# A change to a kernel

A Trainium2 kernel in raw Bass. Each change is traced through the code before it is run; then its result is given, and at the end why.

## The inputs

From the reference program:

~~~python
kernel_name = 'mk_xattn_ffn_d4_seqx_r8_c213b9'
~~~

The reference program's inputs, by name, type and shape:

~~~text
x: float32 [32, 64, 128]
ctx_1024: float32 [32, 64, 128]
_lenS2: int32 [32]
mask_BxS2_bk0: bool [32, 64]
L0_xattn_igate_w: float32 [4, 384]
L0_xattn_igate_b: float32 [4]
L0_xattn_fgate_w: float32 [4, 384]
L0_xattn_fgate_b: float32 [4]
L0_xattn_out_w: float32 [128]
L0_ffn_router_w: float32 [8, 128]
L0_ffn_w1: float32 [8, 256, 128]
L0_ffn_b1: float32 [8, 256]
L0_ffn_w2: float32 [8, 128, 256]
L0_ffn_b2: float32 [8, 128]
L1_xattn_Wq: float32 [128, 1024]
L1_xattn_Wk: float32 [128, 1024]
L1_xattn_Wv: float32 [128, 1024]
L1_xattn_Wo: float32 [1024, 128]
L1_xattn_q_norm_w: float32 [64]
L1_xattn_k_norm_w: float32 [64]
L1_ffn_gate_w: float32 [8, 128]
L1_ffn_up_w: float32 [8, 128, 128]
L1_ffn_up_b: float32 [8, 128]
L1_ffn_down_w: float32 [8, 128, 128]
L1_ffn_down_b: float32 [8, 128]
L1_ffn_sh_up_w: float32 [128, 128]
L1_ffn_sh_up_b: float32 [128]
L1_ffn_sh_down_w: float32 [128, 128]
L1_ffn_sh_down_b: float32 [128]
L2_xattn_sa_wq: float32 [128, 1024]
L2_xattn_sa_wk: float32 [128, 1024]
L2_xattn_sa_wv: float32 [128, 1024]
L2_xattn_sa_wo: float32 [1024, 128]
L2_xattn_sa_bo: float32 [128]
L2_xattn_ca_wq: float32 [128, 1024]
L2_xattn_ca_wk: float32 [128, 1024]
L2_xattn_ca_wv: float32 [128, 1024]
L2_xattn_ca_wo: float32 [1024, 128]
L2_xattn_ca_bo: float32 [128]
L2_xattn_ln1_g: float32 [128]
L2_xattn_ln1_b: float32 [128]
L2_xattn_ln2_g: float32 [128]
L2_xattn_ln2_b: float32 [128]
L2_xattn_ln3_g: float32 [128]
L2_xattn_ln3_b: float32 [128]
L2_xattn_fc1_w: float32 [128, 512]
L2_xattn_fc1_b: float32 [512]
L2_xattn_fc2_w: float32 [512, 128]
L2_xattn_fc2_b: float32 [128]
L2_ffn_ternary_weight: int32 [128, 128]
L2_ffn_bias: float32 [128]
L2_ffn_act_scale: float32 []
L3_xattn_Wq: float32 [128, 128]
L3_xattn_bq: float32 [128]
L3_xattn_Wk: float32 [128, 128]
L3_xattn_bk: float32 [128]
L3_xattn_Wv: float32 [128, 128]
L3_xattn_bv: float32 [128]
L3_xattn_Wo: float32 [128, 128]
L3_xattn_bo: float32 [128]
L3_ffn_W_in: float32 [128, 512]
L3_ffn_b_in: float32 [512]
L3_ffn_W_out: float32 [512, 128]
L3_ffn_b_out: float32 [128]
~~~

## The kernel

This version passes the check below. Parts that the changes do not touch are left out, as marked.

~~~python
from contextlib import ExitStack
import concourse.bass as bass
from concourse import mybir
F32 = mybir.dt.float32
I32 = mybir.dt.int32
U32 = mybir.dt.uint32
U8 = mybir.dt.uint8
ALU = mybir.AluOpType
ACT = mybir.ActivationFunctionType
AX = mybir.AxisListType.X
ABSMAX = bass.bass_isa.ReduceOp.absmax
P = 128
B, S, D = 32, 64, 128
T = B * S
TILES = T // P
PAIRS = TILES // 2
PT = 2 * P
NEG = 3.0e38
# ... lines 19 to 37 left out
class Stage:
    def __init__(self, index, units, before, sems, reps=PAIRS, ring=6, shift=0, banks=None):
        self.index, self.units, self.reps, self.shift, self.banks = index, units, reps, shift, banks
# ... lines 41 to 45 left out
        self.ring = ring
    def bank(self, name):
        if self.banks:
            return self.banks[name]
        return (self.names.index(name) + self.shift) % self.ring
# ... lines 51 to 59 left out
    def emptied(self, p, name):
        return self._emptied(p, self.names.index(name), 0)
# ... lines 62 to 73 left out
def build_program(nc, wpack, x_in, ctxT_in, rows_in, moeb_in, lens_in, mask_in, tern_in, scale_in, out,
                  layers=8):
    es = ExitStack()
    with es:
# ... lines 78 to 91 left out
        ctxT_all = sb("ctxT_all", [P, T])
        tok_all = sb("tok_all", [P, TILES, D])
        neg_len = sb("neg_len", [P, T])
        neg_mask = sb("neg_mask", [P, T])
        rows = sb("rows", [P, len(ROWS), D])
        moeb = sb("moeb", [9, 2, D])
        ternw = sb("ternw", [P, D])
        ident = sb("ident", [P, P])
# ... lines 100 to 109 left out
        nhalf = sb("nhalf", [P, 32])
        euler = sb("euler", [P, 16])
        work = sb("work", [P, 12288])
        small = sb("small", [P, 512])
        iota8 = sb("iota8", [P, 16])
# ... lines 115 to 117 left out
        neg_hsel = sb("neg_hsel", [P, 4])
# ... lines 119 to 122 left out
        headmask = sb("headmask", [P, 16])
        headmask8 = sb("headmask8", [P, 8])
        causal = sb("causal", [P, S])
        restart = sb("restart", [P, PT])
        restart_neg = sb("restart_neg", [P, PT])
        iseq = sb("iseq", [P, S])
        lensf = sb("lensf", [P, B])
# ... lines 130 to 133 left out
        big = es.enter_context(nc.psum_tensor("banks", [P, 8, 512], F32))
        def bank(i):
            return big[:, i, :]
        ybank = bank(6)[:, 0:PT].rearrange("p (u d) -> p u d", u=2)
        xtbank = bank(7)[:, 0:PT]
        lens_i = work[:, 10944:10944 + B].bitcast(I32)
        mask_u8 = work[:, 11264:11264 + T // 4].bitcast(U8)
        tern_i = work[:, 11008:11008 + D].bitcast(I32)
        def row(name, n=2):
            i = ROWS.index(name)
            return rows[:, i:i + 1, :].to_broadcast([P, n, D])
# ... lines 145 to 151 left out
        rest_in = sem("rest_in")
        consts_made = sem("consts_made")
        ident_made = sem("ident_made")
        selectors_made = sem("selectors_made")
        converted = sem("converted")
# ... lines 157 to 161 left out
        xt_filled = sem("xt_filled")
        xt_stored = sem("xt_stored")
# ... lines 164 to 179 left out
        scans = [[(f"arg{p}", "a"), (f"qa{p}", "v"), (f"qb{p}", "v")] for p in range(PAIRS)]
# ... lines 181 to 198 left out
        moe0.body = stage(moe_units(False), PAIRS - 1)
# ... lines 200 to 206 left out
        att1.body = stage(scores4 + queries8 + [("sums", "a")] + turned4 + scaling8[0:4] + mixed4 + scaling8[4:8]
                          + values4, PAIRS - 1)
# ... lines 209 to 213 left out
        moe1.body = stage([("route", "v"), ("combT", "a")] + ups5 + spreads4, PAIRS - 1)
# ... lines 215 to 240 left out
        att3.body = stage([("o", "v")] + second2 + queries1 + turned3 + first2, PAIRS - 2, banks=banks3)
# ... lines 242 to 256 left out
        def norm_stats(v, src, held=main):
            st, mv, var, _ = held
# ... lines 259 to 264 left out
            v.reduce_sum(var, mv[:, :, 1:3], AX).then_inc(var_ready, 1)
        def norm_apply(v, src, dst, value, held=main):
            _, mv, _, rstd = held
# ... lines 268 to 284 left out
        def take_root_of(g, value, held):
            g.wait_ge(var_ready, value)
            _, _, var, rstd = held
            g.tensor_tensor(rstd, var, nhalf[:, 0:2], ALU.pow).then_inc(rstd_ready, 1)
# ... lines 289 to 307 left out
        def prev_pair(p):
            return p + (PAIRS - 1) if isinstance(p, int) else p + (PAIRS - 1)
# ... lines 310 to 316 left out
        lstm_rhs = work[:, 2048:3072].rearrange("p (f b h q) -> p f b h q", f=2, b=2, h=4)
        gate_rows = work[:, 6400:8480]
        lstm_ig, lstm_lf, lstm_cs, lstm_g, lstm_G, lstm_m = (
# ... lines 320 to 327 left out
        lstm_z, lstm_e = (work[64:P, 3328 + PT * k:3328 + PT * k + PT] for k in (1, 2))
        lstm_center = work[:, 10512:10640]
        lstm_ow = work[:, 10640:10640 + PT]
# ... lines 331 to 341 left out
        rows_taken = sem("rows_taken")
        abs_made = sem("abs_made")
        ln_made = sem("ln_made")
        g_made = sem("g_made")
        rhs_made = sem("rhs_made")
        m_made = sem("m_made")
# ... lines 348 to 350 left out
        ow_made = sem("ow_made")
# ... lines 352 to 356 left out
        squared = Handoff("lstm_squared", 1)
        hvar_made = Handoff("lstm_hvar_made", 1)
# ... lines 359 to 364 stand in the diff
                for t in range(4 * c, 4 * c + 4):
                    v.bn_stats(st16[:, t, :], x_all[:, t, :])
# ... lines 367 to 372 left out
            def apply(p):
# ... lines 374 to 376 left out
                for u in range(2):
                    t = 2 * p + u
                    ins = v.tensor_scalar(normed[p % 2][:, u, :], x_all[:, t, :], mv16[:, t, 0:1], rstd16[:, t:t + 1],
                                          ALU.subtract, ALU.mult)
# ... lines 381 to 393 left out
            def selectors():
                v.wait_ge(ident_made, 1)
                fold = small[0:64, 0:32]
                v.tensor_tensor(fold, ident[0:64, 0:32], ident[0:64, 32:64], ALU.add)
                v.tensor_tensor(qmask[:], quarter[:, 0:2], quarter[:, 2:4], ALU.add)
                v.drain()
                v.reduce_sum(tsel[0:64, :], fold.rearrange("p (t h) -> p t h", h=4), AX)
                v.reduce_sum(hsel[0:64, :], fold.rearrange("p (t h) -> p h t", h=4), AX)
                v.drain()
                v.tensor_scalar(neg_hsel[0:64, :], hsel[0:64, :], -1.0, None, ALU.mult)
                v.drain().then_inc(selectors_made, 1)
                v.scalar_tensor_tensor(out=lstm_center.rearrange("p (h e) -> p h e", h=4),
# ... lines 406 to 437 stand in the diff
            apply(1)
            gates_spread()
            apply(2)
            apply(3)
# ... lines 442 to 453 stand in the diff
            act.activation(lstm_z[:, here], gates_banks[f][64:P, 0:P], ACT.Identity, bias=w("gate_bias")[64:P, 1:2])
            act.activation(lstm_ig[:, here], gates_banks[f][0:64, 0:P], ACT.Identity, bias=w("gate_bias")[0:64, 0:1]) \
                .then_inc(rows_taken, 1)
        def logarithms_by(act, f):
            here = slice(P * f, P * f + P)
            act.wait_ge(abs_made, f + 1)
            act.activation(lstm_e[:, here], lstm_e[:, here], ACT.Exp, scale=-1.0)
            act.drain()
            act.activation(lstm_e[:, here], lstm_e[:, here], ACT.Ln, bias=1.0).then_inc(ln_made, 1)
# ... lines 463 to 472 left out
        def first_tensor(pe):
            def gates(p):
                pe.wait_ge(xt_stored, p + 2)
                for u in range(2):
                    f, t = (2 * p + u) // 8, (2 * p + u) % 8
                    for k in range(2):
                        ins = pe.matmul(gates_banks[f][:, 0:P], gate_rows[:, 1024 * k + P * t:1024 * k + P * t + P],
                                        (ctxT_all if k else xT_all)[:, PT * p + P * u:PT * p + P * u + P],
# ... lines 481 to 484 left out
            for p in range(PAIRS):
# ... lines 486 to 488 left out
                for u in range(2):
                    ins = pe.transpose(turn_banks[p % 2][:, u * P:(u + 1) * P], normed[p % 2][:, u, :], ident[:])
                ins.then_inc(xt_filled, 1)
                if p == 0:
                    pe.wait_ge(gates_merged, 1)
                    pe.wait_ge(ctx_in_done, 16)
                else:
                    gates(p - 1)
            gates(PAIRS - 1)
        def lstm_tensor(pe):
            s = lstm
            def values(p):
                if p:
                    pe.wait_ge(*v_taken.at(p - 1, 1))
                for u in range(2):
                    c = PT * p + P * u
                    ins = pe.matmul(v_bank[:, u * P:(u + 1) * P], ctxT_all[:, c:c + P], lstm_center, start=True,
                                    stop=True)
                ins.then_inc(v_filled.sem, 1)
            def products(p):
                pe.wait_ge(staged, p + 1)
                if p == 1:
                    pe.wait_ge(rows_taken, 2)
                for g, name in enumerate("ab"):
                    pe.wait_ge(*s.bank_free(0, f"q{name}{p}"))
                for u in range(2):
                    for b in range(2):
                        c = (2 * u + b) * S
                        for g, name in enumerate("ab"):
                            bk = bank(s.bank(f"q{name}{p}"))
                            ins = pe.matmul(bk[b * S:(b + 1) * S, u * P:(u + 1) * P],
                                            ctxT_all[g * S:(g + 1) * S, PT * p + c:PT * p + c + S],
# ... lines 521 to 524 left out
            def exponents(p):
# ... lines 526 to 529 left out
                for u in range(2):
                    t = 2 * p + u
                    for b in range(2):
                        ins = pe.matmul(bk[b * S:(b + 1) * S, u * PT:(u + 1) * PT], lstm_lhs[:, t, b * S:(b + 1) * S],
                                        lstm_rhs[:, t // 8, b, :, :], start=True, stop=True)
                ins.then_inc(banks_filled, 1)
            def heads(p):
                pe.wait_ge(*s.emptied(0, f"qb{p}"))
# ... lines 538 to 551 left out
            pe.wait_ge(rows_taken, 1)
            exponents(0)
            products(0)
            for p in range(PAIRS):
                if p in (0, 2):
                    f = p // 2
                    pe.wait_ge(m_made, f + 1)
                    pe.transpose(em_bank[:, 32 * f:32 * f + 32], lstm_m[0:32, P * f:P * f + P], ident[0:32, 0:32]) \
                        .then_inc(em_filled, 1)
                if p + 1 < PAIRS:
                    values(p + 1)
# ... lines 563 to 568 stand in the diff
            turn_normed(pe, g_of(lstm, PAIRS - 1))
        def lstm_scalar(act):
# ... lines 571 to 579 left out
            def queries(p):
                act.wait_ge(xt_stored, p + 2)
                act.wait_ge(inputs_used, p)
                for h in range(2):
                    act.activation(lstm_q[p % 2][:, h, :], cols(xT_all, p), ACT.Copy, scale=qmask[:, h:h + 1])
                act.drain().then_inc(staged, 1)
            def maxima(f):
                act.wait_ge(em_filled, f + 1)
                act.activation(lstm_em[:, 32 * f:32 * f + 32], em_bank[:, 32 * f:32 * f + 32], ACT.Exp, scale=-1.0) \
# ... lines 589 to 594 stand in the diff
                if p == 2:
                    maxima(1)
                if p + 1 < PAIRS:
                    values(p + 1)
                    if p >= 1:
                        act.wait_ge(*s.emptied(0, f"qb{p - 1}"))
                    decay(p + 1)
                if p + 2 < PAIRS:
                    queries(p + 2)
# ... lines 604 to 610 left out
                    store_turned(act, g_of(s, p) - 1, p - 2)
        def lstm_scalar_late(act):
# ... lines 613 to 621 stand in the diff
                    v.wait_ge(banks_filled, s.filled(0, f"q{name}{p}"))
                    own = [t[p % 2].rearrange("p (u k) -> p u k", u=2)[:, :, P * g:P * g + P] for t in (lstm_C, lstm_D)]
# ... lines 624 to 626 left out
            def sums(p):
# ... lines 628 to 636 left out
                v.reduce_sum(lstm_hs, lstm_s[p % 2], AX)
# ... lines 638 to 651 left out
                v.drain()
                norm_stats(v, pair(x_all, p))
# ... lines 654 to 687 stand in the diff
            residual(PAIRS - 1)
            opening[1](v)
            ending(PAIRS - 1)
        def lstm_pool(g):
            s = lstm
            def constants():
                g.affine_select(out=headmask[:], in_=headmask[:], compare_op=ALU.is_ge, fill=0.0, base=0,
                                pattern=[[-8, 16]], channel_multiplier=1)
                g.drain()
                g.affine_select(out=headmask[:], in_=headmask[:], compare_op=ALU.is_ge, fill=0.0, base=7,
                                pattern=[[8, 16]], channel_multiplier=-1)
                g.iota(ix[:].rearrange("p u e -> p (u e)").bitcast(I32), [[1, 16]], base=0, channel_multiplier=0)
                g.iota(xs[:, 0:S].bitcast(I32), [[1, S]], base=0, channel_multiplier=0)
                g.drain()
                g.tensor_copy(iota8[:], ix[:].rearrange("p u e -> p (u e)").bitcast(I32))
                g.tensor_copy(iseq[:], xs[:, 0:S].bitcast(I32))
                g.drain().then_inc(consts_made, 1)
            def queries(p):
                g.wait_ge(xt_stored, p + 2)
                if p >= 2:
                    g.wait_ge(inputs_used, p)
                g.tensor_tensor(lstm_q[p % 2], cols(xT_all, p)[:, None, :].to_broadcast([P, 2, PT]),
                                qmask[:, :, None].to_broadcast([P, 2, PT]), ALU.mult)
                g.drain().then_inc(staged, 1)
            def spread(p):
                f, t = p // 4, 2 * (p % 4)
                g.wait_ge(g_made, f + 1)
                g.tensor_tensor(lstm_lhs[0:32, 2 * p:2 * p + 2, :],
                                lstm_g[0:32, None, P * f:P * f + P].to_broadcast([32, 2, P]),
                                tsel[0:32, t:t + 2, None].to_broadcast([32, 2, P]), ALU.mult)
                g.drain().then_inc(lhs_made.sem, 1)
            def selectors(f, lo, hi):
                g.tensor_copy(lstm_lhs[64:128, 8 * f + lo:8 * f + hi, :].rearrange("p t (b k) -> p (t b) k", b=2),
                              ident[64:128, None, 64:128].to_broadcast([64, 2 * (hi - lo), S]))
# ... lines 722 to 725 left out
            g.wait_ge(selectors_made, 1)
            g.tensor_copy(lstm_rhs[64:128].rearrange("p f b h q -> p (f b h) q"),
                          causal[64:128, None, :].to_broadcast([64, 16, S]))
            g.drain()
            g.tensor_copy(lstm_rhs[0:32].rearrange("p f b h q -> p (f b) h q"),
                          hsel[0:32, None, :, None].to_broadcast([32, 4, 4, S]))
            g.drain()
# ... lines 733 to 744 stand in the diff
                g.wait_ge(*hvar_made.at(p, 1))
                g.tensor_tensor(lstm_hq, lstm_ht, nhalf[:, 0:8], ALU.pow).then_inc(hroot_made.sem, 1)
                if p >= 1:
                    take_root(g, s, p - 1, 1)
# ... lines 749 to 754 stand in the diff
        mx8 = small[:, 16:32].rearrange("p (u e) -> p u e", u=2)
        ds8 = small[:, 32:48].rearrange("p (u e) -> p u e", u=2)
# ... lines 757 to 765 left out
        def moe(s):
# ... lines 767 to 771 left out
            def tensor(pe):
                def first_free(ring, i, p, name):
                    if ring.names.index(name) < ring.ring:
                        if ring is s.last:
                            return s.body.last_in(ring.bank(name))
                        if isinstance(p, int):
                            return lstm.last_in(ring.bank(name))
                    return ring.bank_free(i, name)
                def part(ring, i, p):
                    g = g_of(s, p)
                    pe.wait_ge(staged, g + 1 - PAIRS)
                    for name in ring.names:
# ... lines 784 to 794 left out
                        elif name == "combT":
                            for u in range(2):
                                ins = pe.transpose(bk[0:8, u * P:(u + 1) * P], comb[:, u, 0:8], ident[:])
                        elif name.startswith("up"):
# ... lines 799 to 802 left out
                        else:
                            j = int(name[4:])
                            settle(pe)
                            pe.wait_ge(*ring.emptied(i, f"up{2 * j + 1}"))
# ... lines 807 to 820 left out
                        if name == "down3":
                            pe.wait_ge(*ring.emptied(i, "combT"))
# ... lines 823 to 832 left out
            def scalar(act):
                def part(ring, i, p):
                    for name in ring.names:
# ... lines 836 to 849 left out
                        if name == "up1" and ring is s.body and isinstance(p, int):
# ... lines 851 to 858 left out
            def sort(v, ring, i, p):
# ... lines 860 to 866 left out
                v.tensor_tensor(ds8, mx8, mx8[:, :, 0:1].to_broadcast([P, 2, 8]), ALU.subtract) \
# ... lines 868 to 872 left out
            def weigh(v, p):
# ... lines 874 to 880 left out
                for u in range(2):
                    v.tensor_scalar(comb[:, u, 0:8], iota8[:, 0:8], idxf[:, u, 0:1], wtop[:, u, 0:1],
                                    ALU.is_equal, ALU.mult)
                    v.tensor_scalar(comb2[:, u, :], iota8[:, 0:8], idxf[:, u, 1:2], wtop[:, u, 1:2],
# ... lines 885 to 887 left out
            def add_up(v, p):
                for u in range(2):
                    v.reduce_sum(xr[:, u, :], prod[:, u, :, :].rearrange("p e d -> p d e"), AX)
# ... lines 891 to 896 left out
                norm_stats(v, pair(x_all, p))
            def ending(v, p):
# ... lines 899 to 904 stand in the diff
                        if ring is s.last and prog[att1][4][2](v, name):
                            continue
# ... lines 907 to 913 left out
                        bk = bank(ring.bank(name)).rearrange("p (u e d) -> p u e d", u=2, e=2)
                        for u in range(2):
# ... lines 916 to 921 stand in the diff
                    sort(v, ring, i, p)
                    add_up(v, p - 1)
                    weigh(v, p)
# ... lines 925 to 930 stand in the diff
                step(s.last, 0, PAIRS - 1)
            opening = (lambda v: sort(v, s.body, 0, 0)), (lambda v: weigh(v, 0))
            closing = (lambda v: add_up(v, PAIRS - 1)), (lambda v: ending(v, PAIRS - 1))
            def pool(g, p):
                g.wait_ge(*asked.at(p, 1))
                g.tensor_tensor(es8, euler[:].rearrange("p (u e) -> p u e", u=2), ds8, ALU.pow).then_inc(given.sem, 1)
            return tensor, scalar, vector, pool, (None, None, None), opening, closing
        def moe_shared(s):
# ... lines 939 to 981 left out
            def tensor(pe, follow):
                def down(p, k, scaled):
                    if not isinstance(p, int) or p:
# ... lines 985 to 994 left out
                def part(ring, i, p, k, loop=False):
# ... lines 996 to 1012 left out
                    pe.wait_ge(*ring.emptied(i, "combT"))
# ... lines 1014 to 1032 left out
                    if ring is s.epi:
                        follow(pe)
                        pe.wait_ge(*ring.emptied(i, "up4"))
# ... lines 1036 to 1058 left out
            def vector_steps(v):
# ... lines 1060 to 1092 left out
                def scale(ring, i, k):
                    for g in range(4):
                        v.wait_ge(*ring.emptied(i, f"up{g}"))
# ... lines 1096 to 1104 left out
                def ending(p):
# ... lines 1106 to 1108 left out
                    v.tensor_tensor(pair(tok_all, p), xn[:], row("sa_bo"), ALU.add).then_inc(xn_ready, 1)
# ... lines 1110 to 1144 left out
            def pool(g, p):
                g.wait_ge(*asked.at(p, 1))
                g.tensor_tensor(es8, euler[:].rearrange("p (u e) -> p u e", u=2), ds8, ALU.pow).then_inc(given.sem, 1)
# ... lines 1148 to 1155 left out
        pT = work[:, 8192:10240].rearrange("p (u c t) -> p u c t", u=2, c=8)
# ... lines 1157 to 1159 left out
        def soft_in(v, s, i, p, u, neg, h):
            every = sm[:, u, :].rearrange("p (g k) -> p g k", k=S)
            if neg is not None:
# ... lines 1163 to 1169 left out
                v.reduce_max(mxs[:, u, :], every, AX)
                v.drain()
                v.tensor_tensor(every, every, mxs[:, u, :, None].to_broadcast([P, 16, S]), ALU.subtract) \
                    .then_inc(h["arg"].sem, 1)
                return
            for half in range(2):
                v.wait_ge(banks_filled, s.filled(i, f"s{u}{half}"))
                v.reduce_max(mxs[:, u, 8 * half:8 * half + 8],
                             bank(s.bank(f"s{u}{half}")).rearrange("p (g k) -> p g k", k=S), AX)
            v.drain()
            for half in range(2):
                v.tensor_tensor(every[:, 8 * half:8 * half + 8, :],
                                bank(s.bank(f"s{u}{half}")).rearrange("p (g k) -> p g k", k=S),
                                mxs[:, u, 8 * half:8 * half + 8, None].to_broadcast([P, 8, S]), ALU.subtract) \
# ... lines 1184 to 1188 left out
        def soft_out(v, p, u, h):
            every = sm[:, u, :].rearrange("p (g k) -> p g k", k=S)
            v.wait_ge(*h["exp"].at(p, u + 1))
            v.reduce_sum(rs[:, u, :], every, AX)
# ... lines 1193 to 1197 left out
        def probs_turned(pe, s, i, p, u, ready):
            pe.wait_ge(*ready.at(p, u + 1))
            for half in range(2):
                name = f"p{u}{half}"
                pe.wait_ge(*s.bank_free(i, name))
                for c in range(4):
# ... lines 1204 to 1211 stand in the diff
        def attention(tag, s, wq, wk, wv, wo, group, neg, end):
            h = {k: Handoff(f"{tag}_{k}", 2) for k in ("arg", "exp", "prob")}
# ... lines 1214 to 1219 left out
            vv, pT, oT = (work[:, 2048 * k:2048 * k + 2048] for k in range(3))
            vv = vv.rearrange("p (u n) -> p u n", u=2)
            pT, oT = (t.rearrange("p (u c t) -> p u c t", u=2, c=8) for t in (pT, oT))
            qT, kT = (work[:, 2048 * k:2048 * k + 2048].rearrange("p (c t) -> p c t", t=PT) for k in (4, 5))
            head_roots = restart_neg[:]
# ... lines 1225 to 1233 left out
            gains = restart[:].rearrange("p (k d) -> p k d", k=2)
# ... lines 1235 to 1238 left out
            def first_free(ring, i, name):
                if ring.names.index(name) < ring.ring:
                    if ring is s.pro:
                        return moe0.body.last_in(ring.bank(name))
                    if ring is s.body and isinstance(i, int):
                        return s.pro.last_in(ring.bank(name))
                return ring.bank_free(i, name)
            def emptied_before(ring, i, name):
                if isinstance(i, int):
                    return s.pro.emptied(0, name)
# ... lines 1249 to 1260 left out
            def make_gains(v):
                v.wait_ge(weights_in[group], 16)
                v.memset(head_sum, 0.0)
                for k in range(2):
                    v.tensor_scalar(gains[:, k, :], ident[:], w("a1_norm")[:, k:k + 1], None, ALU.mult)
# ... lines 1266 to 1269 left out
            def project(pe, ring, i, p, c):
                wt, src = (wq, xT_all) if c < 4 else (wk, ctxT_all)
# ... lines 1272 to 1277 left out
            def sums(pe, ring, i, p):
                settle(pe)
                pe.wait_ge(*ring.emptied(i, "qk7"))
# ... lines 1281 to 1339 left out
            def tensor(pe, follow):
# ... lines 1341 to 1358 left out
                def mix(ring, i, u):
                    settle(pe)
                    pe.wait_ge(*ring.emptied(i, f"p{u}1"))
# ... lines 1362 to 1506 left out
            def pool(g, p):
                for c in pooled:
                    k, a = c // 4, 2 * (c % 4)
                    own = (kT if k else qT)[:, a:a + 2, :]
                    g.wait_ge(*s.body.emptied(p, f"qk{c}"))
# ... lines 1512 to 1515 left out
        def plain_attention(tag, s, wq, wk, wv, wo, source, neg, end):
# ... lines 1517 to 1555 left out
            def tensor(pe, follow):
# ... lines 1557 to 1599 left out
                def result(ring, i, prefix):
                    for u in range(2):
                        settle(pe)
                        pe.wait_ge(*ring.emptied(i, f"{prefix}o{u}1"))
# ... lines 1604 to 1717 left out
        def end_residual(bias):
# ... lines 1719 to 1726 left out
            def third_part(v, tiles):
                v.tensor_tensor(x_all[:, tiles, :], x_all[:, tiles, :], row(bias, tiles.stop - tiles.start), ALU.add)
            return first_part, second_part, third_part
        def centred_scaled(v, t, held, gain):
            _, mv, _, _ = held
            for u in range(2):
                v.scalar_tensor_tensor(t[:, u, :], t[:, u, :], mv[:, u, 0:1], rows[:, ROWS.index(gain), :],
                                       ALU.subtract, ALU.mult)
        def end_decoder(gain, shift, bias):
# ... lines 1736 to 1743 left out
            def second_part(v, s, p):
# ... lines 1745 to 1751 left out
                if s is catt:
                    v.tensor_tensor(pair(x_all, p), pair(x_all, p), row("ln3_b"), ALU.add)
                v.drain()
                v.tensor_tensor(pair(tok_all, p), xn[:], row(bias), ALU.add)
# ... lines 1756 to 1763 left out
        def inner_root(p):
            return roots[ffn2][0] + (1 if isinstance(p, int) and p == 0 else 3 * p)
        def outer_root(p):
            return roots[ffn2][0] + (2 if isinstance(p, int) and p == 0 else 3 * p + 1)
        def tern_root(p):
            return roots[ffn2][0] + (24 if isinstance(p, int) and p == PAIRS - 1 else 3 * p + 5)
        def outer_turn(p):
            return g_of(ffn2, 0) + (1 if isinstance(p, int) and p == 0 else 2 * p)
        def tern_turn(p):
            return g_of(ffn2, 0) + (2 * p + 3 if not isinstance(p, int) or p < PAIRS - 2 else p + 9)
        def bias_row(pe, y, name):
            pe.matmul(y, ones[:], rows[0:1, ROWS.index(name), :], start=True, stop=False)
        def keep_busy(pe, k, n):
            for _ in range(n):
                pe.matmul(bank(k), ident[:], ctxT_all[:, 0:2 * PT], start=True, stop=True)
        def ffn_up(pe, p):
            settle(pe)
            pe.wait_ge(xt_stored, g_of(ffn2, p) + 2 - PAIRS)
            up_product(pe, ffn2, p, w("fc1"), cols(xT_all, p))
        def ffn_tensor_head(pe):
            pe.wait_ge(act_emptied, ffn2.base["a"])
            ffn_up(pe, 0)
        def ffn_tensor(pe):
            s = ffn2
            def down(p):
                settle(pe)
                pe.wait_ge(*s.emptied(p, "up1"))
# ... lines 1791 to 1793 left out
            def ternary(p):
                settle(pe)
                pe.wait_ge(*tern_ready.at(p, 1))
                for u in range(2):
                    bias_row(pe, tbank[:, u, :], "tern_b")
                    ins = pe.matmul(tbank[:, u, :], tz[:, u * P:(u + 1) * P], ternw[:], start=False, stop=True)
                ins.then_inc(tern_filled.sem, 1)
            pe.wait_ge(converted, 1)
# ... lines 1802 to 1817 left out
            keep_busy(pe, 3, 1)
            turn_normed(pe, tern_turn(PAIRS - 3))
            ternary(PAIRS - 2)
            keep_busy(pe, 3, 2)
# ... lines 1822 to 1843 left out
        def ffn_scalar(act):
# ... lines 1845 to 1871 left out
            ins.then_inc(h3["spread"].sem, 2)
# ... lines 1873 to 1876 left out
        def ffn_vector(v):
# ... lines 1878 to 1884 left out
            def stream_added(p):
                v.drain()
                v.wait_ge(rstd_ready, inner_root(p))
                for u in range(2):
                    here = x_all[:, bass.ds(2 * p + u, 1), :]
# ... lines 1890 to 1909 left out
            v.wait_ge(rest_in, 96)
# ... lines 1911 to 1979 left out
        def att3_scores(pe, ring, i, p, u):
            pe.wait_ge(*h3["spread"].at(p, u + 1))
# ... lines 1982 to 1994 left out
        def att3_probs_turned(pe, ring, i, p, u, read=None):
# ... lines 1996 to 2006 left out
        def att3_tensor(pe):
# ... lines 2008 to 2023 left out
            def heads_turned(ring, i, source):
                settle(pe)
                pe.wait_ge(*ring.emptied(i, source))
                for u in range(2):
                    ins = pe.transpose(obank[:, u * P:(u + 1) * P], o3[:, u, :], ident[:])
# ... lines 2029 to 2046 left out
            def part(ring, i, p, turn):
                if ring is s.body:
                    pe.wait_ge(*ring.emptied_before(i, "p11"))
                elif ring is s.epi:
                    pe.wait_ge(*s.body.emptied(PAIRS - 3, "p11"))
# ... lines 2052 to 2069 left out
                if ring is s.epi:
                    keep_busy(pe, 5, 1)
                    pe.wait_ge(*ring.emptied(i, "p01"))
# ... lines 2073 to 2081 left out
                if ring is s.epi:
                    pe.wait_ge(*ring.emptied(i, "p11"))
                    heads(ring, i, p, "o_last", (1,))
# ... lines 2085 to 2090 stand in the diff
                part(s.body, p - 1, p, True)
            part(s.epi, 0, PAIRS - 1, True)
# ... lines 2093 to 2098 left out
        def att3_scalar(act):
# ... lines 2100 to 2103 left out
            def part(ring, i, p, turn):
                soft_exp(act, p, 0, 8.0 ** -0.5, h3)
                if ring is not s.one:
# ... lines 2107 to 2114 stand in the diff
                if ring is s.one:
                    store_turned(act, g_of(s, p), PAIRS - 1)
# ... lines 2117 to 2124 left out
        def att3_pool(g, ring, i):
            g.wait_ge(*ring.emptied(i, "qk"))
            for u in range(2):
                g.tensor_tensor(kx[:, 2 * u:2 * u + 2, :, :],
                                k3[:, u * P:(u + 1) * P].rearrange("p (b k) -> p b k", b=2)[:, :, None, :]
                                .to_broadcast([P, 2, 8, S]),
                                headmask8[:, None, :, None].to_broadcast([P, 2, 8, S]), ALU.mult) \
                    .then_inc(h3["spread"].sem, 1)
        def att3_vector(v):
# ... lines 2134 to 2162 left out
            v.tensor_tensor(x_all[:], x_all[:], row("l3_bo", TILES), ALU.add)
# ... lines 2164 to 2169 left out
            v.tensor_reduce(amax[:, 4:5], xT_all[:, 0:early], AX, ALU.max, apply_absolute_value=True)
            end3[1](v, s, PAIRS - 2)
            v.drain()
            v.tensor_reduce(amax[:, 5:6], xn[:].rearrange("p u d -> p (u d)"), AX, ALU.max, apply_absolute_value=True)
            divided(s.epi, 0, "o_last")
            end3[2](v, slice(0, TILES // 2))
            end3[0](v, s, PAIRS - 1)
            end3[2](v, slice(TILES // 2, TILES - 2))
# ... lines 2178 to 2190 left out
        def round16(v, ap, src, sc):
            v.tensor_scalar(ap, src, sc, ROUND, ALU.mult, ALU.add)
            v.drain()
            return v.tensor_scalar(ap, ap, ROUND, -32768.0, ALU.subtract, ALU.max)
        def hid3_tensor(pe):
            s = hid3
            turn_normed(pe, LAST)
            pe.wait_ge(amax_asked, 1)
# ... lines 2199 to 2205 stand in the diff
                for c in range(4):
                    pe.wait_ge(*s.bank_free(d, f"up{c}"))
# ... lines 2208 to 2231 left out
        def quantise_weights(v):
            wo4 = w("l3_out").rearrange("p (c f) -> p c f", f=D)
            sc, inv = (wsc[:, 512 * i:512 * i + 512] for i in (1, 2))
            v.tensor_reduce(amax[:, 4:8], wo4, AX, ALU.max, apply_absolute_value=True)
# ... lines 2236 to 2242 left out
            v.tensor_scalar(w("l3_in"), w("l3_in"), ROUND, -128.0, ALU.subtract, ALU.max)
            v.tensor_scalar(w("l3_out"), w("l3_out"), ROUND, -128.0, ALU.subtract, ALU.max)
# ... lines 2245 to 2253 left out
        def hid3_vector(v):
            s = hid3
            v.drain()
            v.tensor_reduce(amax[:, 6:7], xn[:].rearrange("p u d -> p (u d)"), AX, ALU.max, apply_absolute_value=True)
            v.drain()
            v.tensor_reduce(amax[:, 0:1], amax[:, 4:7], AX, ALU.max).then_inc(amax_asked, 1)
            v.wait_ge(amax_turned, 1)
            v.reduce_max(amax[0:1, 1:2], amax_row, AX)
            v.drain().then_inc(amax_found, 1)
            end3[2](v, slice(TILES - 2, TILES))
# ... lines 2264 to 2272 left out
            def maxima(d):
                for c in range(4):
                    v.wait_ge(*s.emptied(d, f"up{c}"))
# ... lines 2276 to 2284 left out
            v.tensor_reduce(amax[:, 0:1], small[:, 0:16], AX, ALU.max).then_inc(amax_asked, 1)
            v.wait_ge(amax_given, 3)
            scales(v, amax[:, 1:2], amax[:, 2:3], amax[:, 3:4], 32767.0)
        def hid3_pool(g):
            g.wait_ge(q_ready.sem, 2)
            g.partition_all_reduce(amax[:, 7:8], nhalf[:, 0:1], P, ABSMAX).then_inc(amax_given, 1)
# ... lines 2291 to 2357 left out
        def stage_inputs(g, s, p):
# ... lines 2359 to 2363 left out
            if s in (att1, catt, att3):
                g.tensor_copy(cs[:], cols(ctxT_all, p))
# ... lines 2366 to 2385 left out
        def _(sp):
# ... lines 2387 to 2391 left out
            for i in range(5):
                a = wcol[bounds[i]][0]
                z = wcol[bounds[i + 1]][0] if bounds[i + 1] else WIDTH
                if i == 1:
                    sp.dma_start(ctxT_all[:], ctxT_in).then_inc(ctx_in_done, 16)
                    sp.dma_start(rows[:], rows_in.partition_broadcast(P)).then_inc(rest_in, 16)
                    sp.dma_start(moeb[:], moeb_in).then_inc(rest_in, 16)
                    sp.dma_start(lens_i, lens_in.partition_broadcast(P)).then_inc(rest_in, 16)
                    sp.dma_start(mask_u8, mask_in.partition_broadcast(P)).then_inc(rest_in, 16)
                    sp.dma_start(tern_i, tern_in).then_inc(rest_in, 16)
                    sp.dma_start(actscale[:, 0:1], scale_in.partition_broadcast(P)).then_inc(rest_in, 16)
# ... lines 2403 to 2414 left out
        def _(g):
            def first_root(c):
# ... lines 2417 to 2425 stand in the diff
                g.memset(lstm_v[k][:, :, 32:33], 1.0)
            g.drain()
            first_root(0)
            first_root(1)
            g.affine_select(out=ident[:], in_=ident[:], compare_op=ALU.not_equal, fill=1.0, base=0,
# ... lines 2431 to 2434 left out
            for b in range(2):
                g.affine_select(out=causal[b * S:(b + 1) * S, :], in_=causal[b * S:(b + 1) * S, :],
                                compare_op=ALU.is_ge, fill=-MASKED, base=0, pattern=[[1, S]], channel_multiplier=-1)
# ... lines 2438 to 2537 left out
        def _(v):
# ... lines 2539 to 2562 left out
        def _(act):
# ... lines 2564 to 2570 left out
        def _(pe):
# ... lines 2572 to 2578 left out
def pack(i):
# ... lines 2580 to 2583 left out
    ig, fg = a["L0_xattn_igate_w"], a["L0_xattn_fgate_w"]
# ... lines 2585 to 2636 left out
~~~

## The check

Each version is built for the chip and then run in the instruction-level simulator with its race detector on. The run must end, and the outputs must be finite and agree with the reference within bounds. A version can fail by a data race, a semaphore race, a deadlock, NaN or inf, wrong values, a read of memory that it has not written, or a refusal by the build. The simulator fills memory that was never written with NaN and refuses most reads of bytes that still belong to an earlier tile.

## Change 1, to the kernel above

~~~diff
--- before.py
+++ after.py
@@ -359,6 +359,34 @@
         hroot_made = Handoff("lstm_hroot_made", 1)
         scaled = Handoff("lstm_scaled", 1)
         weighted = Handoff("lstm_weighted", 1)
+        def magnitudes(v, f):
+            here = slice(P * f, P * f + P)
+            v.wait_ge(rows_taken, f + 1)
+            v.scalar_tensor_tensor(out=lstm_e[:, here], in0=lstm_z[:, here], scalar=-1.0, in1=lstm_z[:, here],
+                                   op0=ALU.mult, op1=ALU.max).then_inc(abs_made, 1)
+        def forget_sums(v, f):
+            here = slice(P * f, P * f + P)
+            lf, ig = lstm_lf[:, here], lstm_ig[:, here]
+            v.wait_ge(ln_made, f + 1)
+            v.scalar_tensor_tensor(out=lf, in0=lstm_z[:, here], scalar=0.0, in1=lstm_e[:, here], op0=ALU.min,
+                                   op1=ALU.subtract)
+            v.drain()
+            v.tensor_tensor_scan(lstm_cs[:, here], restart[0:64, here], lf, 0.0, ALU.mult, ALU.add)
+            v.tensor_tensor(ig, ig, lf, ALU.add)
+            v.drain()
+        def running_maxima(v, f):
+            here = slice(P * f, P * f + P)
+            v.tensor_tensor(lstm_g[:, here], lstm_ig[:, here], lstm_cs[:, here], ALU.subtract).then_inc(g_made, 1)
+            v.drain()
+            v.tensor_tensor_scan(lstm_G[:, here], restart_neg[0:64, here], lstm_g[:, here], -NEG, ALU.add, ALU.max)
+            v.drain()
+            v.tensor_tensor(lstm_rhs[32:64, f, :, :, :],
+                            lstm_G[32:64, here].rearrange("p (b q) -> p b q", b=2)[:, :, None, :]
+                            .to_broadcast([32, 2, 4, S]),
+                            neg_hsel[32:64, None, :, None].to_broadcast([32, 2, 4, S]), ALU.mult) \
+                .then_inc(rhs_made, 1)
+            v.tensor_tensor(lstm_m[0:32, here], lstm_cs[0:32, here], lstm_G[0:32, here], ALU.add) \
+                .then_inc(m_made, 1)
         def first_vector(v):
             def stats(c):
                 v.wait_ge(x_in_done[c // 2], 16)
@@ -406,32 +434,6 @@
                                        in0=quarter[:, :, None].to_broadcast([P, 4, 32]), scalar=-1.0 / 32,
                                        in1=ident[:].rearrange("p (h e) -> p h e", h=4), op0=ALU.mult, op1=ALU.add) \
                     .then_inc(center_made, 1)
-            def magnitudes(f):
-                here = slice(P * f, P * f + P)
-                v.wait_ge(rows_taken, f + 1)
-                v.scalar_tensor_tensor(out=lstm_e[:, here], in0=lstm_z[:, here], scalar=-1.0, in1=lstm_z[:, here],
-                                       op0=ALU.mult, op1=ALU.max).then_inc(abs_made, 1)
-            def scans(f):
-                here = slice(P * f, P * f + P)
-                z, e, lf, cs_, ig, sg, sG = (t[:, here] for t in (lstm_z, lstm_e, lstm_lf, lstm_cs, lstm_ig, lstm_g,
-                                                                  lstm_G))
-                v.wait_ge(ln_made, f + 1)
-                v.scalar_tensor_tensor(out=lf, in0=z, scalar=0.0, in1=e, op0=ALU.min, op1=ALU.subtract)
-                v.drain()
-                v.tensor_tensor_scan(cs_, restart[0:64, here], lf, 0.0, ALU.mult, ALU.add)
-                v.tensor_tensor(ig, ig, lf, ALU.add)
-                v.drain()
-                v.tensor_tensor(sg, ig, cs_, ALU.subtract).then_inc(g_made, 1)
-                v.drain()
-                v.tensor_tensor_scan(sG, restart_neg[0:64, here], sg, -NEG, ALU.add, ALU.max)
-                v.drain()
-                v.tensor_tensor(lstm_rhs[32:64, f, :, :, :],
-                                lstm_G[32:64, here].rearrange("p (b q) -> p b q", b=2)[:, :, None, :]
-                                .to_broadcast([32, 2, 4, S]),
-                                neg_hsel[32:64, None, :, None].to_broadcast([32, 2, 4, S]), ALU.mult) \
-                    .then_inc(rhs_made, 1)
-                v.tensor_tensor(lstm_m[0:32, here], lstm_cs[0:32, here], lstm_G[0:32, here], ALU.add) \
-                    .then_inc(m_made, 1)
             for c in range(4):
                 stats(c)
             apply(0)
@@ -442,12 +444,11 @@
             selectors()
             apply(4)
             apply(5)
-            magnitudes(0)
+            magnitudes(v, 0)
             apply(6)
-            scans(0)
+            forget_sums(v, 0)
             apply(7)
-            magnitudes(1)
-            scans(1)
+            running_maxima(v, 0)
         def gates_taken_by(act, f):
             here = slice(P * f, P * f + P)
             act.wait_ge(gates_filled, f + 1)
@@ -563,6 +564,9 @@
                     exponents(p + 1)
                     products(p + 1)
                 heads(p)
+                if p == PAIRS - 1:
+                    for _ in range(8):
+                        pe.matmul(bank(7)[:, PT:2 * PT], ident[:], ctxT_all[:, 0:PT], start=True, stop=True)
                 if p >= 2:
                     turn_normed(pe, g_of(s, p) - 1)
         def lstm_tensor_late(pe):
@@ -589,6 +593,8 @@
                     .then_inc(em_made, 1)
             values(0)
             logarithms_by(act, 1)
+            act.wait_ge(selectors_made, 1)
+            queries(1)
             decay(0)
             maxima(0)
             for p in range(PAIRS):
@@ -613,9 +619,6 @@
             store_turned(act, g_of(lstm, PAIRS - 1), PAIRS - 2)
         def lstm_vector(v, opening):
             s = lstm
-            def masks():
-                v.tensor_scalar(neg_len[:], neg_len[:], -NEG, None, ALU.mult)
-                v.drain().then_inc(converted, 1)
             def decayed(p):
                 v.wait_ge(*decay_made.at(p, 1))
                 for g, name in enumerate("ab"):
@@ -654,34 +657,22 @@
             def ending(p):
                 v.wait_ge(xt_filled, g_of(s, p) + BUMP)
                 norm_apply(v, pair(x_all, p), xn, root(s, p, 1)).then_inc(xn_ready, 1)
-            def converts():
-                v.wait_ge(rest_in, 96)
-                v.tensor_scalar(lstm_ow.rearrange("p (u d) -> p u d", u=2), row("out_w"), 1.0, None, ALU.add) \
-                    .then_inc(ow_made, 1)
-                v.tensor_copy(lensf[:], lens_i)
-                v.tensor_copy(ternw[:], tern_i)
-                v.drain()
-                v.tensor_scalar(ternw[:], ternw[:], -1.0, None, ALU.add)
-                v.wait_ge(consts_made, 1)
-                v.reduce_sum(headmask8[:], headmask[:].rearrange("p (g j) -> p j g", j=8), AX)
-                v.tensor_tensor(neg_len[:].rearrange("p (b k) -> p b k", k=S),
-                                iseq[:, None, :].to_broadcast([P, B, S]),
-                                lensf[:, :, None].to_broadcast([P, B, S]), ALU.is_ge)
+            magnitudes(v, 1)
+            forget_sums(v, 1)
             decayed(0)
-            converts()
+            running_maxima(v, 1)
+            v.wait_ge(rest_in, 96)
+            v.tensor_scalar(lstm_ow.rearrange("p (u d) -> p u d", u=2), row("out_w"), 1.0, None, ALU.add) \
+                .then_inc(ow_made, 1)
             decayed(1)
             for p in range(PAIRS):
                 v.drain()
                 sums(p)
                 if p >= 1:
                     residual(p - 1)
-                else:
-                    masks()
                 scale(p)
                 if p + 2 < PAIRS:
                     decayed(p + 2)
-                elif p + 2 == PAIRS:
-                    v.tensor_scalar(neg_mask[:], mask_u8, -NEG, None, ALU.mult)
                 if p >= 1:
                     ending(p - 1)
             opening[0](v)
@@ -733,12 +724,12 @@
             selectors(0, 0, 4)
             queries(0)
             spread(0)
-            queries(1)
             spread(1)
-            constants()
             selectors(0, 4, 8)
+            spread(2)
+            spread(3)
             selectors(1, 0, 8)
-            for p in range(2, PAIRS):
+            for p in range(4, PAIRS):
                 spread(p)
             g.wait_ge(ow_made, 1)
             for p in range(PAIRS):
@@ -749,6 +740,8 @@
                 g.wait_ge(*scaled.at(p, 1))
                 g.tensor_tensor(lstm_w[p % 2], lstm_n[p % 2].rearrange("p (u d) -> p u d", u=2),
                                 lstm_ow.rearrange("p (u d) -> p u d", u=2), ALU.mult).then_inc(weighted.sem, 1)
+                if p == 2:
+                    constants()
                 if p + 2 == PAIRS:
                     stage_inputs(g, moe0, 0)
         lg = small[:, 0:16].rearrange("p (u e) -> p u e", u=2)
@@ -899,6 +892,20 @@
                 v.wait_ge(xt_filled, g_of(s, p) + BUMP)
                 norm_apply(v, pair(x_all, p), xn, root(s, p, 1)).then_inc(xn_ready, 1)
             def vector(v):
+                def converts():
+                    v.tensor_copy(lensf[:], lens_i)
+                    v.tensor_copy(ternw[:], tern_i)
+                    v.drain()
+                    v.tensor_scalar(ternw[:], ternw[:], -1.0, None, ALU.add)
+                    v.wait_ge(consts_made, 1)
+                    v.reduce_sum(headmask8[:], headmask[:].rearrange("p (g j) -> p j g", j=8), AX)
+                    v.tensor_tensor(neg_len[:].rearrange("p (b k) -> p b k", k=S),
+                                    iseq[:, None, :].to_broadcast([P, B, S]),
+                                    lensf[:, :, None].to_broadcast([P, B, S]), ALU.is_ge)
+                def masks():
+                    v.tensor_scalar(neg_len[:], neg_len[:], -NEG, None, ALU.mult)
+                    v.tensor_scalar(neg_mask[:], mask_u8, -NEG, None, ALU.mult)
+                    v.drain().then_inc(converted, 1)
                 def combine(ring, i, p):
                     v.drain()
                     for name in ring.names[1:]:
@@ -916,6 +923,8 @@
                             ins = v.tensor_tensor(prod[:, u, 2 * j:2 * j + 2, :], bk[:, u, :, :],
                                                   comb[:, u, 2 * j:2 * j + 2, None].to_broadcast([P, 2, D]), ALU.mult)
                         ins.then_inc(dve_emptied, 1)
+                        if ring is s.body and isinstance(p, int) and j == 1:
+                            converts()
                     v.drain()
                 def step(ring, i, p):
                     v.drain()
@@ -925,6 +934,7 @@
                     ending(v, p - 1)
                     combine(ring, i, p)
                 combine(s.body, 0, 0)
+                masks()
                 prog[att1][5](v)
                 with v.Fori(1, PAIRS - 1) as p:
                     step(s.body, p, p)
@@ -1204,8 +1214,8 @@
                     ins = pe.transpose(bank(s.bank(name))[:, c * P:(c + 1) * P],
                                        sm[:, u, 512 * half + c * P:512 * half + (c + 1) * P], ident[:])
                 ins.then_inc(banks_filled, 1)
-        def store_probs(act, s, i, u, pT=pT):
-            for half in range(2):
+        def store_probs(act, s, i, u, pT=pT, halves=(0, 1)):
+            for half in halves:
                 act.wait_ge(banks_filled, s.filled(i, f"p{u}{half}"))
                 act.activation(pT[:, u, 4 * half:4 * half + 4, :].rearrange("p c t -> p (c t)"),
                                bank(s.bank(f"p{u}{half}")), ACT.Copy).then_inc(act_emptied, 1)
@@ -2085,6 +2095,7 @@
                     turn_normed(pe, g_of(s, p))
                     heads_turned(ring, i, "o_last")
                     result(p)
+                    keep_busy(pe, 5, 2)
             part(s.one, 0, 0, False)
             part(s.body, 0, 1, False)
             with pe.Fori(2, PAIRS - 1) as p:
@@ -2107,8 +2118,9 @@
                     heads_taken(p - 1)
                 if ring is not s.epi:
                     att3_queries_taken(act, ring, i)
-                store_probs(act, ring, i, 0)
+                store_probs(act, ring, i, 0, halves=(0,))
                 soft_exp(act, p, 1, 8.0 ** -0.5, h3)
+                store_probs(act, ring, i, 0, halves=(1,))
                 if turn:
                     store_turned(act, g_of(s, p) - 1, p - 2)
                 store_probs(act, ring, i, 1)
@@ -2199,7 +2211,7 @@
             pe.transpose(amax_row, amax[:, 0:1], ident[:]).then_inc(amax_turned, 1)
             pe.wait_ge(amax_found, 1)
             pe.matmul(amax_spread, ones[:], amax[0:1, 1:2], start=True, stop=True).then_inc(amax_turned, 1)
-            keep_busy(pe, 5, 2)
+            keep_busy(pe, 5, 3)
             wv = w("l3_in").rearrange("p (c f) -> p c f", f=P)
             for d in range(PAIRS // 2):
                 pe.wait_ge(q_ready.sem, d + 1)
@@ -2417,9 +2429,11 @@
                 g.wait_ge(var_ready, c + 1)
                 g.tensor_tensor(rstd16[:, 4 * c:4 * c + 4], var16[:, 4 * c:4 * c + 4], nhalf[:, 0:4], ALU.pow) \
                     .then_inc(rstd_ready, 1)
-            g.memset(ident[:], 0.0)
             g.memset(nhalf[:], -0.5)
             g.memset(euler[:], 2.718281828459045)
+            g.drain()
+            g.tensor_tensor(iota8[:, 0:2], euler[:, 0:2], nhalf[:, 0:2], ALU.pow)
+            g.memset(ident[:], 0.0)
             g.memset(headmask[:], 1.0)
             g.memset(causal[:], 0.0)
             for k in range(2):
~~~

### Trace

1. Hunks in order.
 - `magnitudes`, `forget_sums` and `running_maxima` are hoisted out of `first_vector`; `scans` is split in two.
 - `first_vector` ends with half 0 only.
 - `lstm_tensor` gains eight matmuls into `bank(7)[:, PT:2*PT]` at p = 7.
 - `lstm_scalar` gains a `selectors_made` wait and `queries(1)`.
 - `lstm_vector` runs half 1 around `decayed(0)`; `masks` and `converts` leave it.
 - `lstm_pool` drops `queries(1)`, moves `spread(2)` and `spread(3)` up, and moves `constants()` to p = 2.
 - `moe.vector` receives `converts` (at j == 1 of the first pair) and `masks`.
 - `store_probs` gets `halves`, and att3 splits its call. `keep_busy(pe, 5, 2)` is added in the att3 epilogue, and hid3's count goes from 2 to 3.
 - The Pool start-up gets an early pow into `iota8[:, 0:2]`, and `ident`'s memset moves.

2. Half 0 of the scans. `forget_sums(v, 0)` writes `lf`, drains, writes `cs` and `ig`, drains. After `apply(7)`, `running_maxima(v, 0)` reads `ig` and `cs`, so a drain separates writer and reader. `g` is drained before the second scan, and `G` before `rhs` and `m`. Counts of `g_made`, `rhs_made` and `m_made` remain 1 then 2, from Vector alone.

3. Half 1: is there a cycle? Vector runs `magnitudes(v, 1)` (`rows_taken` 2, `abs_made` 2), then `forget_sums` waits `ln_made` 2. ACT supplies that in `logarithms_by(act, 1)`, before its new `queries(1)`. Then `decayed(0)` waits `decay_made` and the q banks of pair 0. ACT's `decay(0)` follows `queries(1)`, which waits `inputs_used` 1. `products(0)`, which fills those banks, needs `staged` 1 from Pool's `queries(0)`. `exponents(0)` needs half 0 values, already made in `first_vector`. Nothing there needs `running_maxima(v, 1)`. Pool waits `g_made` 2 only from `spread(4)` on, and PE wants `m_made` 2 only at p = 2. The chain ends.

4. `staged` now has Pool as first incrementer and ACT as second. Could ACT's increment meet `pe.wait_ge(staged, 1)`? ACT first does `act.wait_ge(inputs_used, p)` with p = 1, and the increment sits on a drain after that. If the first count is posted by `products(0)`, that wait is already past. The increment's own line is left out. The pairing at p = 2 in the earlier code, Pool's `queries(1)` then ACT's `queries(2)` behind `inputs_used` 2, has the same shape. The new operand `qmask[:, h:h + 1]` is covered by `act.wait_ge(selectors_made, 1)`, whose increment is on a drain after `qmask` is written.

5. Pool's `spread` order against `selectors`. `exponents(2)` reads tiles 4 and 5 of `lstm_lhs`, and `exponents(3)` reads 6 and 7. `selectors(0, 4, 8)` writes those before `spread(2)`. `selectors(1, 0, 8)` writes tiles 8 to 15 before `spread(4)`. Each spread increments on a drain after its predecessors, so the count for pair p still implies its selector tiles.

6. `constants()` after p = 2. It writes `headmask`, `ix`, `xs`, `iota8` and `iseq`. Vector writes `ix` in `opening[0]`, after the loop, whose `scale(7)` depends on Pool's root for pair 7, issued after `constants()` and its drain. `opening[1]` reads `iota8` later still. `stage_inputs(g, moe0, 0)` comes at p = 6 on the same queue. `headmask` and `iseq` are read in `converts` behind `v.wait_ge(consts_made, 1)`. Whether `xs` or `ix` shares bytes with LSTM buffers is in left-out lines.

7. `converts` and `masks`. The removed block's `rest_in` 96 wait stays on Vector ahead of `lstm_ow`: six DMAs at 16 make 96. `converts` runs for `ring is s.body and isinstance(p, int) and j == 1`. `combine(s.body, 0, 0)` satisfies it once; the Fori index is not an int and the last step uses another ring. `lensf` and `ternw` are drained before use. `neg_len` is written at j = 1, then `combine` ends with `v.drain()`, then `masks` scales it in place. `neg_mask` is written here too, and `converted` still reaches 1 on a drain.

8. Are the raw inputs still intact? `lens_i` is at 10944, `tern_i` at 11008:11136, `mask_u8` at 11264:11776 of `work`. att1's `kT` covers 10240:12288, but att1's prologue banks follow moe0's body, and `masks()` precedes `prog[att1][5](v)`. moe0's own regions are left out and cannot be settled.

9. Dummy matmuls in bank 7. Columns 256 to 511 are written while `xtbank` is columns 0 to 255. The turn made at PE p = 6 is read by ACT's `store_turned` at its p = 6; could that read overlap the dummies? `heads(7)` shows a wait on `qb7`, which Vector empties and which does not order that ACT read. No bytes overlap, but the Trainium skill's PSUM page says a same-bank, same-quadrant access by two engines collides even at disjoint columns. `heads` has further waits in left-out lines, so an unordered overlap in time is possible but not shown. `start=True` clears bits over the bank; the transposes there do not accumulate. This point stays open.

10. att3's split. ACT stores p00, does `soft_exp(act, p, 1, ...)`, then stores p01: `act_emptied` still rises in name order. `soft_exp` waits for the second half's `arg`. In `att3.body`, `second2` stands ahead of `turned3`; if it holds those scores, they need no p01 store. The unit lists are partly left out, but no printed wait closes a cycle.

11. Busy work on bank 5 follows `result(p)` in the epilogue, after the waits on p01, p11 and the turned heads; the same epilogue already uses bank 5 as filler. hid3's extra one repeats an existing write on the same queue.

12. Start-up: `euler` and `nhalf` are set, drained, then the pow into `iota8[:, 0:2]` runs on SBUF operands. `constants()` later overwrites `iota8[:]` on Pool after drains. `ident`'s memset still precedes `g.drain()` and its `affine_select`.

13. Weighing: no printed line gives a certain fault. The riskiest new access is the bank 7 filler, byte-disjoint from `xtbank` by `bank(7)[:, PT:2*PT]`; a bank conflict is the leading way to fail. Next are the late reads of `work` in moe0, which `masks()` at least places before att1. The moved `staged` producer stands after `act.wait_ge(inputs_used, p)`, but which increment meets that wait is in left-out lines. The forecast is a pass, with moderate confidence.

Verdict before the run: it passes the check (chance of passing: 72 in 100).

### Result

The version failed with a data race.

~~~text
PsumBankConflict: PSUM bank conflict (core 0): PE WRITE(banks) and the earlier Activation READ(banks) both use PSUM bank 7, partitions 0-31, and nothing orders them: the earlier instruction is Activation instruction #67 and engine PE is only synchronized with Activation instructions through #64.
Prior Instruction I-3096 : ACT Activation wait:S[xt_filled]>=77 out=[dt.float32@xT_all_set+1024:[[2048, 128], [1, 256]]] in=[dt.float32@banks_set+3584:[[4096, 128], [1, 256]], 0, 1, 0] func=ActivationFunctionType.Copy  update:S[xt_stored]++1
Current Instruction I-4713 :  PE Matmult out=[dt.float32@banks_set+3840:[[4096, 128], [1, 256]]] in=[dt.float32@ctxT_all_set:[[2048, 128], [1, 256]], dt.float32@ident_set:[[128, 128], [1, 128]]] start_tensor_calc=True stop_tensor_calc=True tile_size=(128, 128) tile_position=(0, 0) 
~~~

## Trying a fix

Step 9 found this. Offset 3840 is the filler at `bank(7)[:, PT:2 * PT]`; 3584 is `xtbank`, read by Activation #67 into pair 4's columns (1024). PE knows Activation only through #64, so the filler needs that store's `xt_stored` count, 8 + 5 + 1 = 14, first.

~~~diff
--- before.py
+++ after.py
@@ -566,4 +566,5 @@
                 heads(p)
                 if p == PAIRS - 1:
+                    pe.wait_ge(xt_stored, g_of(s, p) - 1)
                     for _ in range(8):
                         pe.matmul(bank(7)[:, PT:2 * PT], ident[:], ctxT_all[:, 0:PT], start=True, stop=True)
~~~

With `g_of(s, 7)` equal to 15, inferred from the `p + 2` waits, the wait asks for 14 and so covers #67 and earlier Activation reads. The turn that #67 needs is issued at p = 6, so no cycle is likely; `turn_normed` next likely needs the same count. The risks are that count, which rests on left-out lines, and a later fault such as the bank 5 filler or the moved conversions. A pass is likelier than not. Chance of passing: 80 in 100.

The patched version passed the check.

The check passes with the wait, so the count is enough to order the reported pair; the patched version was not run on a chip. The count 14 rests partly on left-out lines. The patch cures the fault and keeps all eight fillers in bank 7, but gives up their overlap with pair 4's store. The bank 5 fillers drew no message; the other hunks were not tested alone.

## Why change 1 failed

The deciding rule, no two engines in one bank × quadrant at once, is in the Trainium skill's PSUM page, which adds that a colliding read mostly gets wrong data. On a chip the fault would show whenever the two overlap in time; whether they do was not measured. Before the change, PE's next write to bank 7 after `heads(7)` was likely the turn that `turn_normed` makes; its body, with any wait of its own, is left out.

The trace in hindsight. Step 9 cited the right rule and saw that the `qb7` wait does not order the Activation read, then left the point open. Step 13 named a bank conflict as the leading way to fail, yet the forecast was a pass at 72 in 100. The weighing went wrong.

The printed code pointed to the gap, though part of `heads` is left out: the added loop has no wait of its own, it precedes `turn_normed(pe, g_of(s, p) - 1)`, and ACT's store runs on another queue. A collision that only timing could prevent should have weighed as a failure, since the check looks for missing order.

Step 6 also stated that Vector writes `ix` in `opening[0]` and that `scale(7)` depends on Pool's root; neither line is printed, so those are likely rather than shown. In the patched version the other bank fillers and the `work` reads drew no message.

To carry over. When an access to PSUM is added on PE, ACT or Vector, filler matmuls included, find each access of the other two engines to the same bank and quadrant that may run beside it, and the wait that orders the two; disjoint columns of the same bank and quadrant do not replace that wait.
